# A change to a kernel

A Trainium2 kernel in raw Bass. Each change is traced through the code before it is run; then its result is given, and at the end why.

## The inputs

From the reference program:

~~~python
kernel_name = 'mk_audio_tower_d1_tok_audfeat512_r4_da5b27'
~~~

The reference program's inputs, by name, type and shape:

~~~text
x: float32 [32, 750, 128]
L0_tok_W: float32 [2048, 128]
L0_tok_b: float32 [128]
L0_tok_gamma: float32 [128]
L0_tok_beta: float32 [128]
L0_attn_gamma: float32 [128]
L0_attn_w_qkv: float32 [128, 1536]
L0_attn_b_qkv: float32 [1536]
L0_attn_w_a: float32 [128, 512]
L0_attn_b_a: float32 [512]
L0_attn_w_out: float32 [512, 128]
L0_attn_b_out: float32 [128]
L0_ffn_router_w: float32 [16, 128]
L0_ffn_router_b: float32 [16]
L0_ffn_w1: float32 [16, 512, 128]
L0_ffn_b1: float32 [16, 512]
L0_ffn_w2: float32 [16, 128, 512]
L0_ffn_b2: float32 [16, 128]
~~~

## The kernel

This version passes the check below. Parts that the changes do not touch are left out, as marked.

~~~python
from contextlib import ExitStack
import concourse.bass as bass
from concourse import mybir
F32 = mybir.dt.float32
F32R = mybir.dt.float32r
U32 = mybir.dt.uint32
I32 = mybir.dt.int32
ALU = mybir.AluOpType
ACT = mybir.ActivationFunctionType
AX_X = mybir.AxisListType.X
BATCH, SEQ, D = 32, 750, 128
TOKEN_SIZE, STRIDE = 16, 8
WIN = (SEQ - TOKEN_SIZE) // STRIDE + 1
CELLS = WIN + TOKEN_SIZE // STRIDE - 1
HALVES = TOKEN_SIZE // STRIDE
HEADS, DH = 8, 64
INNER = HEADS * DH
CHUNKS = INNER // 128
EXPERTS, FF = 16, 512
FFC = FF // 128
TOKENS = BATCH * WIN
GB = 4
GROUPS = BATCH // GB
GT = GB * WIN
BLOCK = 128
CAP = TOKENS + BLOCK
CAP += -CAP % BLOCK
BLOCKS = (2 * TOKENS + EXPERTS * (BLOCK - 1)) // BLOCK
# ... lines 29 to 31 left out
EPS = 1e-5
LOG_CAP = 87.3
SCALE = DH ** -0.5
# ... lines 35 to 41 stand in the diff
ROWS_COLS = 0
for _name, _n in (("gamma", D), ("beta", D), ("b_out", D), ("b_v", INNER), ("router_b", GB * EXPERTS)):
    ROWS[_name] = (ROWS_COLS, _n)
    ROWS_COLS += _n
COLS = {}
COLS_COLS = 0
for _name, _n in (("tok_b", 1), ("attn_gamma", 1), ("b_q", CHUNKS), ("b_k", CHUNKS), ("b_a", CHUNKS),
                  ("b1", EXPERTS * FFC), ("router_w", EXPERTS)):
# ... lines 50 to 55 left out
def at(n, size=1):
    return bass.ds(n, size) if not isinstance(n, int) else slice(n, n + size)
def build(nc, x, tok_w, proj_w, out_w, w1, w2, b2, consts, rows, cols, block_nos, out):
    ctx = ExitStack()
    phase_1 = ExitStack()
    phase_2 = ExitStack()
    phase_3 = ExitStack()
    def sb(name, shape, dt=F32, stack=ctx):
        return stack.enter_context(nc.sbuf_tensor(name, shape, dt))
    def sem(name):
        return ctx.enter_context(nc.semaphore(name))
    with ctx:
# ... lines 68 to 70 left out
        def const_of(name, p=128):
            a, n = CONST[name]
            return const[0:p, a:a + n]
        def row_of(name):
            a, n = ROWS[name]
            return row[:, a:a + n]
# ... lines 77 to 84 left out
        h_all = sb("h_all", [WIN, BATCH * D])
        pad = sb("pad", [128, ROW])
        running = sb("running", [WIN, GB + 1, EXPERTS])
# ... lines 88 to 116 left out
        growth = [sb(f"growth{u}", [128, GT], stack=phase_2) for u in range(2)]
        log_growth = sb("log_growth", [128, GB, WIN + 1], stack=phase_2)
        log_sum = sb("log_sum", [128, GB, WIN + 1], stack=phase_2)
        a_cum = [sb(f"a_cum{u}", [128, GB, WIN], stack=phase_2) for u in range(2)]
        a_inv = [sb(f"a_inv{u}", [128, GB, WIN], stack=phase_2) for u in range(2)]
        kb = [sb(f"kb{u}", [128, GT], stack=phase_2) for u in range(2)]
        qT = [sb(f"qT{u}", [128, GT], stack=phase_2) for u in range(2)]
        kT = [sb(f"kT{u}", [128, GT], stack=phase_2) for u in range(2)]
        attnT = [sb(f"attnT{u}", [WIN, 2, GT], stack=phase_2) for u in range(2)]
        xv_hi = [sb(f"xv_hi{u}", [128, GT], F32R, phase_2) for u in range(2)]
        xv_lo = [sb(f"xv_lo{u}", [128, GT], F32R, phase_2) for u in range(2)]
        v = [sb(f"v{u}", [WIN, GB, INNER], stack=phase_2) for u in range(2)]
        oT = [sb(f"oT{c}", [128, GT], stack=phase_2) for c in range(CHUNKS)]
        stat3 = sb("stat3", [WIN, GB, 6], stack=phase_2)
# ... lines 131 to 136 stand in the diff
        top_logit = sb("top_logit", [WIN, GB], stack=phase_2)
        shifted = sb("shifted", [WIN, GB, EXPERTS], stack=phase_2)
        expd = sb("expd", [WIN, GB, EXPERTS], stack=phase_2)
        exp_sum = sb("exp_sum", [WIN, GB], stack=phase_2)
        exp_rec = sb("exp_rec", [WIN, GB], stack=phase_2)
        probs = sb("probs", [WIN, GB, EXPERTS], stack=phase_2)
        top8 = sb("top8", [WIN, GB, 8], stack=phase_2)
        top8_at = sb("top8_at", [WIN, GB, 8], U32, phase_2)
        top8_atf = sb("top8_atf", [WIN, GB, 8], stack=phase_2)
        chosen = sb("chosen", [WIN, 2, GB, EXPERTS], stack=phase_2)
        both = sb("both", [WIN, GB, EXPERTS], stack=phase_2)
# ... lines 148 to 153 stand in the diff
        n_int = sb("n_int", [1, EXPERTS], I32, phase_3)
        tail_at = sb("tail_at", [1, EXPERTS], I32, phase_3)
        tail_f = sb("tail_f", [1, EXPERTS], stack=phase_3)
# ... lines 157 to 179 left out
        bank = [ctx.enter_context(nc.psum_tensor(f"bank{i}", [128, 512], F32)) for i in range(8)]
# ... lines 181 to 184 left out
        const_in = sem("const_in")
# ... lines 186 to 195 left out
        placed_done = sem("placed_done")
# ... lines 197 to 209 left out
        t2_done = sem("t2_done")
        a_done = sem("a_done")
        e_done = sem("e_done")
# ... lines 213 to 234 stand in the diff
        w1_done = sem("w1_done")
        hidden_ps = sem("hidden_ps")
        hidden_done = sem("hidden_done")
# ... lines 238 to 247 left out
        clip_done = sem("clip_done")
        scan_done = sem("scan_done")
        cum_done = sem("cum_done")
# ... lines 251 to 256 stand in the diff
        pad_done = sem("pad_done")
        running_done = sem("running_done")
        stat1_done = sem("stat1_done")
# ... lines 260 to 262 left out
        mv2_done = sem("mv2_done")
        base2_done = sem("base2_done")
        root2_done = sem("root2_done")
        length_done = sem("length_done")
        guarded_done = sem("guarded_done")
        inverse_done = sem("inverse_done")
# ... lines 269 to 278 stand in the diff
        probs_done = sem("probs_done")
        top8_done = sem("top8_done")
# ... lines 281 to 291 stand in the diff
        nb_f_done = sem("nb_f_done")
        nb_end_done = sem("nb_end_done")
        past_done = sem("past_done")
# ... lines 295 to 300 left out
        blk_t_done = sem("blk_t_done")
        yg_done = sem("yg_done")
        sum_done2 = sem("sum_done2")
# ... lines 304 to 309 stand in the diff
        xv_in = (xv_in0, xv_in1)
        xb_in = [sem(f"xb_in{u}") for u in range(SLOTS)]
        y_out = [sem(f"y_out{u}") for u in range(SLOTS)]
        y_in = [sem(f"y_in{k}") for k in range(OUT_STEPS)]
# ... lines 314 to 320 stand in the diff
        b1_all = col[:, COLS["b1"][0]:COLS["b1"][0] + EXPERTS * FFC]
        router_w = col[:, COLS["router_w"][0]:COLS["router_w"][0] + EXPERTS]
        def by_row(a):
            return a.rearrange("p (b d) -> p b d", b=GB)
        def each_row(name):
            return row_of(name).unsqueeze(1).to_broadcast([WIN, GB, D])
# ... lines 327 to 363 left out
        def has_group(role, lag):
            return 0 <= role - lag < GROUPS
        def has_unit(role, c, lag):
            return 0 <= CHUNKS * role + c - lag < CHUNKS * GROUPS
# ... lines 368 to 435 left out
        def _(pe):
# ... lines 437 to 442 left out
            def step(g, u, role):
                def windows(t, r, half):
                    return t[:].rearrange("p (r b n) -> p r b n", r=STRIDE, b=GB)[:, r, :, half:half + WIN]
                def main(r0, r1):
                    for r in range(r0, r1):
                        for half in range(HALVES):
                            w = slice((half * STRIDE + r) * D, (half * STRIDE + r + 1) * D)
                            mm = split_matmul(bank[u][:, 0:GT], tw_hi[:, w], tw_lo[:, w], windows(x_hi[u], r, half),
# ... lines 451 to 459 left out
                if has_group(role, 1):
# ... lines 461 to 463 left out
                    for b in range(GB):
                        mm = pe.transpose(bank[2][0:WIN, b * D:(b + 1) * D], geluT[1 - u][:, b * WIN:(b + 1) * WIN], ident)
                    mm.then_inc(t1_done, 1)
                if has_group(role, 0):
                    main(2, 5)
                if has_group(role, 3):
                    pe.wait_ge(xs_done, g - 2)
                    for b in range(GB):
                        mm = pe.transpose(bank[3][:, b * WIN:(b + 1) * WIN], xs[1 - u][:, b * D:(b + 1) * D], ident_w)
                    mm.then_inc(t2_done, 1)
# ... lines 474 to 479 left out
            def project_a(g, c):
                project(bank[0], 3 * INNER + c * 128, g).then_inc(a_done, 1)
            def project_v(u, b):
# ... lines 483 to 486 left out
                pe.matmul(bank[5][0:WIN, :], xv_hi[u][:, t], pw_lo[:, w], start=False, stop=True).then_inc(v_done, 1)
# ... lines 488 to 496 left out
                project_v(0, 1)
            def unit(g, u, role, c):
                n = g * CHUNKS + c
# ... lines 500 to 517 stand in the diff
                    if has_unit(role, c, 2):
                        pe.wait_ge(attn_done, n * 2 - 2)
                    for hd in range(2):
                        f = slice(hd * DH, (hd + 1) * DH)
                        for b in range(GB):
                            t = slice(b * WIN, (b + 1) * WIN)
# ... lines 524 to 543 stand in the diff
                        pe.wait_ge(oT_done, n - 2)
                    if c == 2:
                        pe.wait_ge(vT_done, (g + 1) * GB)
                    w = u if c >= 2 else 1 - u
                    for hd in range(2):
                        h0 = (2 * ((c + 2) % CHUNKS) + hd) * DH
                        for b in range(GB):
                            t = slice(b * WIN, (b + 1) * WIN)
                            mm = pe.matmul(bank[2][hd * DH:(hd + 1) * DH, t], v[w][:, b, h0:h0 + DH],
# ... lines 553 to 567 stand in the diff
                        for k in range(CHUNKS):
                            mm = pe.matmul(bank[3][0:WIN, b * D:(b + 1) * D], oT[k][:, b * WIN:(b + 1) * WIN],
                                           ow[:, k * D:(k + 1) * D], start=k == 0, stop=k == CHUNKS - 1)
                    mm.then_inc(proj_done, 1)
            tokenizer_and_attention(pe, step, start, unit)
            def turn_block(j, slot):
                pe.transpose(bank[slot % 2][:, 0:BLOCK], xb[slot][:, 0:D], ident).then_inc(xT_ps, 1)
# ... lines 575 to 577 left out
            def block_step(j, slot, role):
# ... lines 579 to 584 left out
                if has_block(role, 0):
                    pe.wait_ge(xT_done, j + 1)
                    pe.wait_ge(w1_done, j + 1)
                    for f in range(FFC):
                        mm = pe.matmul(bank[4 + slot % 2][:, f * BLOCK:(f + 1) * BLOCK], w1_blk[slot % 2][:, f * 128:(f + 1) * 128],
                                       xbT[slot % 2][:], start=True, stop=True)
                    mm.then_inc(hidden_ps, 1)
                if has_block(role, 1):
# ... lines 593 to 597 left out
                    for f in range(FFC):
                        mm = pe.matmul(bank[6 + p][:, 0:D], hT[p][:, f, :], w2_all[:, bass.ds(e * FF + f * D, D)],
                                       start=f == 0, stop=f == FFC - 1)
                    mm.then_inc(y_ps, 1)
            expert_steps(pe, block_step)
        @block.scalar
        def _(act):
            act.preload_act_table_set("gelu_and_others")
            def split_hi(g, u):
                act.activation(x_hi[u][:], x_raw[u][:], ACT.Copy).then_inc(hi_done, 1)
            act.wait_ge(tw_in, 16)
            act.activation(tw_hi[:], tw_raw[:], ACT.Copy).then_inc(tw_hi_done, 1)
# ... lines 610 to 616 left out
            def step(g, u, role):
                if has_group(role, 1):
# ... lines 619 to 621 left out
                    act.activation(geluT[1 - u][:], bank[1 - u][:, 0:GT], ACT.Gelu, bias=col_of("tok_b")).then_inc(gelu_done, 1)
# ... lines 623 to 625 left out
                if has_group(role, 1):
# ... lines 627 to 629 left out
                    for b in range(GB):
                        ins = act.activation(normed[1 - u][:, b * D:(b + 1) * D], bank[2][0:WIN, b * D:(b + 1) * D], ACT.Identity,
                                             bias=shift1[:, b:b + 1], scale=rstd1[:, b:b + 1])
                    ins.then_inc(normed_done, 1)
                if has_group(role, 3):
                    act.wait_ge(t2_done, g - 2)
                    act.activation(xsT_hi[:, at((g - 3) * GT, GT)], bank[3][:, 0:GT], ACT.Copy).then_inc(xsT_hi_done, 1)
            def exp_minus_a(c, k, reused):
# ... lines 638 to 640 left out
                act.activation(growth[c % 2][:], bank[0][:, 0:GT], ACT.Exp, bias=neg_b_a[:, c:c + 1], scale=-1.0).then_inc(e_done, 1)
# ... lines 642 to 647 left out
            def cumulate(c, k, reused):
                act.wait_ge(scan_done, k + 1)
                if reused:
                    act.wait_ge(qT_done, k - 1)
                    act.wait_ge(kT_done, k - 1)
                act.activation(a_cum[c % 2][:], log_sum[:, :, 1:WIN + 1], ACT.Exp, scale=-1.0).then_inc(cum_done, 1)
                act.activation(a_inv[c % 2][:], log_sum[:, :, 1:WIN + 1], ACT.Exp).then_inc(inv_done, 1)
            def start():
                act.preload_act_table_set("natural_log_exp_and_others")
                act.wait_ge(main_done, GROUPS)
# ... lines 658 to 662 left out
                cumulate(0, 0, False)
            def unit(g, u, role, c):
# ... lines 665 to 670 stand in the diff
                        act.wait_ge(proj_done, g)
                    act.activation(oT[(c + 1) % CHUNKS][:], bank[2][:, 0:GT], ACT.Copy).then_inc(oT_done, 1)
                if has_unit(role, c, -2):
                    exp_minus_a((c + 2) % CHUNKS, n + 2, True)
                if has_unit(role, c, -1):
                    cumulate((c + 1) % CHUNKS, n + 1, has_unit(role, c, 1))
                if has_unit(role, c, 0):
                    act.wait_ge(k_done, n + 1)
                    if has_unit(role, c, 2):
# ... lines 680 to 685 stand in the diff
                if c == 3 and has_group(role, 2):
                    act.wait_ge(shifted_done, g - 1)
                    act.activation(expd[:], shifted[:], ACT.Exp).then_inc(exp_done, 1)
# ... lines 689 to 691 left out
            def block_step(j, slot, role):
                if has_block(role, 0):
                    p = slot % 2
                    e = act.value_load(blk_expert[0:1, at(j)], min_val=0, max_val=EXPERTS - 1)
                    act.wait_ge(hidden_ps, j + 1)
                    for f in range(FFC):
                        ins = act.activation(hT[p][:, f, :], bank[4 + p][:, f * BLOCK:(f + 1) * BLOCK], ACT.Gelu,
                                             bias=b1_all[:, bass.ds(e * FFC + f, 1)])
                    ins.then_inc(hidden_done, 1)
            expert_steps(act, block_step)
        @block.vector
        def _(dve):
            dve.memset(pad[:], 0.0).then_inc(pad_done, 1)
            dve.memset(running[:], 0.0).then_inc(running_done, 1)
            dve.wait_ge(pad_done, 1)
            dve.memset(pad[:, D:D + 1].bitcast(U32), NO_ROW).then_inc(pad_done, 1)
            def split_lo(g, u):
                dve.tensor_tensor(x_lo[u][:, X_SPLIT:], x_raw[u][:, X_SPLIT:], x_hi[u][:, X_SPLIT:].bitcast(F32),
                                  ALU.subtract).then_inc(lo_v_done, 1)
            dve.wait_ge(tw_hi_done, 1)
            dve.tensor_tensor(tw_lo[:], tw_raw[:], tw_hi[:].bitcast(F32), ALU.subtract).then_inc(tw_done, 1)
# ... lines 713 to 717 left out
            dve.wait_ge(const_in, 48)
            dve.tensor_scalar(pw_raw[:], pw_raw[:], col_of("attn_gamma"), None, ALU.mult).then_inc(pw_scaled, 1)
            dve.tensor_scalar(neg_b_a[:], b_a, -1.0, None, ALU.mult).then_inc(neg_b_done, 1)
            dve.wait_ge(pw_hi_done, 1)
            dve.tensor_tensor(pw_lo[:], pw_raw[:], pw_hi[:].bitcast(F32), ALU.subtract).then_inc(pw_done, 1)
            def step(g, u, role):
                if has_group(role, 1):
                    dve.wait_ge(t1_done, g)
                    for b in range(GB):
                        ins = dve.bn_stats(stat1[:, b, :], bank[2][0:WIN, b * D:(b + 1) * D])
                    ins.then_inc(stat1_done, 1)
                    dve.wait_ge(const_in, 48)
                    dve.wait_ge(stat1_done, g)
                    for b in range(GB):
                        ins = dve.bn_aggr(mv1[:, b, :], stat1[:, b, :])
# ... lines 733 to 736 left out
                if has_group(role, 2):
                    dve.wait_ge(h_done, g - 1)
                    for b in range(GB):
                        ins = dve.bn_stats(stat2[:, b, :], h_all[:, at((g - 2) * (GB * D) + b * D, D)])
# ... lines 741 to 743 left out
                    for b in range(GB):
                        ins = dve.bn_aggr(mv2[:, u, b, :], stat2[:, b, :])
# ... lines 746 to 748 left out
                    dve.tensor_scalar(base2[:, GB:2 * GB], mv2[:, u, :, 1], float(D), None, ALU.mult).then_inc(base2_done, 1)
# ... lines 750 to 752 left out
                if has_group(role, 3):
                    dve.wait_ge(xsT_hi_done, g - 2)
                    t = at((g - 3) * GT, GT)
                    dve.tensor_tensor(xsT_lo[:, t], bank[3][:, 0:GT], xsT_hi[:, t].bitcast(F32), ALU.subtract).then_inc(xsT_done, 1)
                if has_group(role, 2):
                    dve.wait_ge(root2_done, g - 1)
                    dve.tensor_tensor(norm2[:, 0, :], root2[:, 0:GB], root2[:, GB:2 * GB], ALU.mult).then_inc(length_done, 1)
# ... lines 760 to 764 left out
                    dve.scalar_tensor_tensor(scale2[:], root2[:, 0:GB], float(D) ** 0.5, norm2[:, 2, :], ALU.mult,
                                             ALU.mult).then_inc(scale2_done, 1)
                    dve.wait_ge(scale2_done, g - 1)
                    for b in range(GB):
                        ins = dve.tensor_scalar(xs[u][:, b * D:(b + 1) * D], h_all[:, at((g - 2) * (GB * D) + b * D, D)],
                                                mv2[:, u, b, 0:1], scale2[:, b:b + 1], ALU.subtract, ALU.mult)
                    ins.then_inc(xs_done, 1)
            def clip(c, k):
                dve.wait_ge(e_done, k + 1)
                dve.tensor_scalar(growth[c % 2][:], growth[c % 2][:], 1.0, 1e10, ALU.add, ALU.min).then_inc(clip_done, 1)
            def scan(k, reused):
# ... lines 776 to 778 left out
                dve.tensor_tensor_scan(log_sum[:].rearrange("p b i -> p (b i)"), log_growth[:].rearrange("p b i -> p (b i)"),
                                       const_of("log_cap"), 0.0, ALU.add, ALU.min).then_inc(scan_done, 1)
            def store_v(w, b, count):
                dve.wait_ge(v_done, count)
                dve.tensor_tensor(v[w][:, b, :], bank[5][0:WIN, :], row_of("b_v"), ALU.add).then_inc(vT_done, 1)
            def start():
                dve.wait_ge(main_done, GROUPS)
# ... lines 786 to 788 left out
                scan(0, False)
                store_v(0, 0, 1)
# ... lines 791 to 796 stand in the diff
                    dve.wait_ge(q_done, n + 1)
# ... lines 798 to 803 stand in the diff
                    dve.wait_ge(sim_done, n * 2 - 1 + hd)
                    if hd == 0 and has_unit(role, c, 3):
                        dve.wait_ge(av_done, n - 2)
                    dve.tensor_tensor(attnT[(c + 1) % 2][:, hd, :], bank[6 + hd][0:WIN, 0:GT], causal,
                                      ALU.mult).then_inc(attn_done, 1)
                if has_unit(role, c, 1):
                    mask(0)
                if has_unit(role, c, 0):
                    dve.wait_ge(kb_done, n + 1)
                    dve.wait_ge(inv_done, n + 1)
                    dve.scalar_tensor_tensor(kT[c % 2][:], a_inv[c % 2][:].rearrange("p b i -> p (b i)"), 1e8,
# ... lines 815 to 830 stand in the diff
                dve.wait_ge(proj_done, g)
                dve.wait_ge(hb_done, g)
                h = at((g - 1) * (GB * D), GB * D)
                dve.tensor_tensor(h_all[:, h], bank[3][0:WIN, :], h_all[:, h], ALU.add).then_inc(h2_done, 1)
                dve.wait_ge(const_in, 48)
                dve.wait_ge(h2_done, g)
# ... lines 837 to 921 stand in the diff
            dve.wait_ge(n_int_done, 1)
            dve.tensor_scalar(nb_int[:], n_int[:], BLOCK.bit_length() - 1, None, ALU.arith_shift_right).then_inc(nb_int_done, 1)
# ... lines 924 to 926 left out
            dve.tensor_tensor_scan(nb_end[:], nb_f[:], zero16[:], 0.0, ALU.add, ALU.add).then_inc(nb_end_done, 1)
# ... lines 928 to 932 left out
            dve.tensor_tensor(past_nb[:], past[:], nb_f[:].unsqueeze(1).to_broadcast([1, BLOCKS, EXPERTS]),
                              ALU.mult).then_inc(past_nb_done, 1)
            dve.tensor_reduce(blk_e[:], past[:], AX_X, ALU.add).then_inc(blk_e_done, 1)
            dve.wait_ge(past_nb_done, 1)
            dve.tensor_reduce(blk_s[:], past_nb[:], AX_X, ALU.add).then_inc(blk_s_done, 1)
            dve.wait_ge(blk_e_done, 1)
            dve.tensor_scalar(blk_expert[:], blk_e[:], float(EXPERTS - 1), None, ALU.min).then_inc(blk_expert_done, 1)
            dve.wait_ge(blk_s_done, 1)
            dve.tensor_tensor(blk_r[:], block_no[:, :, 0], blk_s[:], ALU.subtract).then_inc(blk_r_done, 1)
            dve.tensor_scalar(blk_q[:], blk_e[:], float(CAP), None, ALU.mult).then_inc(blk_q_done, 1)
            dve.wait_ge(blk_q_done, 1)
            dve.scalar_tensor_tensor(blk_t[:], blk_r[:], float(BLOCK), blk_q[:], ALU.mult, ALU.add).then_inc(blk_t_done, 1)
            dve.wait_ge(blk_t_done, 1)
            dve.tensor_scalar(blk_row[:], blk_t[:], float(DUMMY), None, ALU.min).then_inc(table_done, 1)
            dve.wait_ge(table_done, 1)
            dve.wait_ge(experts_in, 48)
            def prepare(j, p):
# ... lines 950 to 952 left out
                dve.tensor_copy(xbT[p][:], bank[p][:, 0:BLOCK]).then_inc(xT_done, 1)
            prepare(0, 0)
            def block_step(j, slot, role):
# ... lines 956 to 959 left out
                if has_block(role, 1):
# ... lines 961 to 963 left out
                    dve.tensor_tensor(yb[p][:], bank[6 + p][:, 0:D], b2_all[:, bass.ds(e * D, D)], ALU.add).then_inc(yb_done, 1)
# ... lines 965 to 967 left out
            for k in range(OUT_STEPS):
# ... lines 969 to 971 left out
                dve.tensor_tensor(f1, f1, f2, ALU.add).then_inc(sum_done2, 1)
                dve.wait_ge(sum_done2, k + 1)
                dve.tensor_tensor(f1, f1, h, ALU.add).then_inc(out_ready, 1)
        @block.gpsimd
        def _(pool):
            def split_lo(g, u):
                pool.tensor_tensor(x_lo[u][:, 0:X_SPLIT], x_raw[u][:, 0:X_SPLIT], x_hi[u][:, 0:X_SPLIT].bitcast(F32),
                                   ALU.subtract).then_inc(lo_p_done, 1)
# ... lines 980 to 983 left out
            pool.wait_ge(const_in, 48)
            pool.wait_ge(pad_done, 2)
            half = BLOCK // 2
            for u in range(2):
                pool.dma_start(sorted_rows[DUMMY + u * half:DUMMY + (u + 1) * half, :], pad[u * half:(u + 1) * half, :]).then_inc(scattered[u], 16)
            def step(g, u, role):
                if has_group(role, 1):
# ... lines 991 to 993 left out
                    pool.tensor_tensor(rstd1[:], var1[:], power[:, 0:GB], ALU.pow).then_inc(rstd1_done, 1)
                    pool.wait_ge(rstd1_done, g)
                    pool.tensor_tensor(shift1[:], neg_mean1[:], rstd1[:], ALU.mult).then_inc(shift1_done, 1)
                if has_group(role, 2):
                    pool.wait_ge(base2_done, g - 1)
                    pool.tensor_tensor(root2[:], base2[:], power, ALU.pow).then_inc(root2_done, 1)
# ... lines 1000 to 1002 left out
                if has_group(role, 1):
                    pool.wait_ge(normed_done, g)
                    pool.tensor_tensor(by_row(scaled[:]), by_row(normed[1 - u][:]), each_row("gamma"), ALU.mult).then_inc(scaled_done, 1)
                    pool.wait_ge(scaled_done, g)
                    pool.tensor_tensor(by_row(h_all[:, at((g - 1) * (GB * D), GB * D)]), by_row(scaled[:]), each_row("beta"), ALU.add).then_inc(h_done, 1)
            def scatter(g, u, batches):
                for b in batches:
                    for t in range(2):
# ... lines 1011 to 1033 stand in the diff
                    last = (slot - 1) % SLOTS
                    pool.wait_ge(yg_done, j)
                    pool.sem_inc(pool_go, 1)
                    pool.indirect_dma_start(results, bass.IndirectOffsetOnAxis(ap=xb[last][:, D:D + 1].bitcast(U32), axis=0),
                                            yg[last][:], None, bounds_check=NO_ROW - 1, oob_is_err=False).then_inc(y_out[last], 16)
            expert_steps(pool, block_step)
def shape_constants(np):
    f = np.float32
    i = np.arange(WIN)
    parts = {
        "ident": np.eye(128),
        "causal": np.tile(np.where(i[None, :] >= i[:, None], SCALE, 0.0), (1, GB)),
        "before": (i[:, None] < i[None, :]).astype(f),
        "ones": np.ones((WIN, WIN)),
        "log_cap": np.tile(np.where(np.arange(WIN + 1) == 0, 0.0, LOG_CAP), (128, GB)),
        "first_row": np.tile(np.arange(EXPERTS) * CAP, (128, GB)),
# ... lines 1050 to 1055 stand in the diff
    for name, a in parts.items():
        out[:a.shape[0], CONST[name][0]:CONST[name][0] + a.shape[1]] = a
    return out
def kernel(x, L0_tok_W, L0_tok_b, L0_tok_gamma, L0_tok_beta, L0_attn_gamma, L0_attn_w_qkv, L0_attn_b_qkv, L0_attn_w_a,
           L0_attn_b_a, L0_attn_w_out, L0_attn_b_out, L0_ffn_router_w, L0_ffn_router_b, L0_ffn_w1, L0_ffn_b1, L0_ffn_w2, L0_ffn_b2):
    import numpy as np
    import concourse.bacc as bacc
    from concourse.bass_utils import run_bass_kernel_spmd
    def repeated(a, n):
        return np.broadcast_to(np.asarray(a).reshape(1, -1), (n, np.asarray(a).size))
    def columns(a):
        return np.asarray(a).reshape(-1, 128).T
    used = np.asarray(x)[:, :CELLS * STRIDE].reshape(GROUPS, GB, CELLS, STRIDE, D)
# ... lines 1069 to 1097 left out
~~~

## The check

Each version is built for the chip and then run in the instruction-level simulator with its race detector on. The run must end, and the outputs must be finite and agree with the reference within bounds. A version can fail by a data race, a semaphore race, a deadlock, NaN or inf, wrong values, a read of memory that it has not written, or a refusal by the build. The simulator fills memory that was never written with NaN and refuses most reads of bytes that still belong to an earlier tile.

## Change 1, to the kernel above

~~~diff
--- before.py
+++ after.py
@@ -35,7 +35,8 @@
 CONST = {}
 CONST_COLS = 0
 for _name, _n in (("ident", 128), ("causal", GT), ("before", WIN), ("ones", WIN), ("log_cap", GB * (WIN + 1)),
-                  ("first_row", GB * EXPERTS), ("expert", GB * EXPERTS), ("result_row", 2 * GB), ("power", 8)):
+                  ("first_row", GB * EXPERTS), ("expert", GB * EXPERTS), ("result_row", 2 * GB),
+                  ("group_tokens", 2 * GB), ("power", 8)):
     CONST[_name] = (CONST_COLS, _n)
     CONST_COLS += _n
 ROWS = {}
@@ -131,6 +132,9 @@
         mv3 = sb("mv3", [WIN, GB, 2], stack=phase_2)
         var3 = sb("var3", [WIN, GB], stack=phase_2)
         rstd3 = sb("rstd3", [WIN, GB], stack=phase_2)
+        neg_mean3 = sb("neg_mean3", [WIN, GB], stack=phase_2)
+        shift3 = sb("shift3", [WIN, GB], stack=phase_2)
+        counts = sb("counts", [WIN, 2, GB, EXPERTS], stack=phase_2)
         xm = [sb(f"xm{u}", [WIN, 2, GB, ROW], stack=phase_2) for u in range(2)]
         xmT = sb("xmT", [128, GT], stack=phase_2)
         logits = sb("logits", [WIN, GB, EXPERTS], stack=phase_2)
@@ -148,6 +152,9 @@
         rank = sb("rank", [WIN, GB, EXPERTS], stack=phase_2)
         ranked = sb("ranked", [WIN, GB, EXPERTS], stack=phase_2)
         place = sb("place", [WIN, 2, GB, EXPERTS], stack=phase_2)
+        place_8 = sb("place_8", [WIN, 2 * GB, 8], stack=phase_2)
+        place_4 = sb("place_4", [WIN, 2 * GB, 4], stack=phase_2)
+        place_2 = sb("place_2", [WIN, 2 * GB, 2], stack=phase_2)
         place_f = sb("place_f", [WIN, 2 * GB], stack=phase_2)
         place_u = [sb(f"place_u{u}", [WIN, 2 * GB], U32, phase_2) for u in range(2)]
         phase_2.close()
@@ -213,22 +220,22 @@
         xv_in0 = sem("xv_in0")
         vT_done = sem("vT_done")
         qT_done = sem("qT_done")
+        xmT_done = sem("xmT_done")
+        router_ps = sem("router_ps")
+        logits_done = sem("logits_done")
         q_done = sem("q_done")
         kb_done = sem("kb_done")
         k_done = sem("k_done")
-        xm_done = sem("xm_done")
-        xmT_ps = sem("xmT_ps")
         kT_done = sem("kT_done")
         attn_done = sem("attn_done")
         sim_done = sem("sim_done")
         both_done = sem("both_done")
+        oT_done = sem("oT_done")
+        prefix_ps = sem("prefix_ps")
+        av_done = sem("av_done")
+        xm_done = sem("xm_done")
         h2_done = sem("h2_done")
-        prefix_ps = sem("prefix_ps")
-        oT_done = sem("oT_done")
-        av_done = sem("av_done")
-        xmT_done = sem("xmT_done")
-        router_ps = sem("router_ps")
-        logits_done = sem("logits_done")
+        xmT_ps = sem("xmT_ps")
         proj_done = sem("proj_done")
         xT_ps = sem("xT_ps")
         xT_done = sem("xT_done")
@@ -251,6 +258,8 @@
         inv_done = sem("inv_done")
         neg_b_done = sem("neg_b_done")
         log_start_done = sem("log_start_done")
+        counts_done = sem("counts_done")
+        shift3_done = sem("shift3_done")
         xm_twice = sem("xm_twice")
         shifted_done = sem("shifted_done")
         exp_done = sem("exp_done")
@@ -269,10 +278,9 @@
         scale2_done = sem("scale2_done")
         hb_done = sem("hb_done")
         stat3_done = sem("stat3_done")
+        dve_go = sem("dve_go")
         mv3_done = sem("mv3_done")
         var3_done = sem("var3_done")
-        rstd3_done = sem("rstd3_done")
-        dest_done = sem("dest_done")
         top_logit_done = sem("top_logit_done")
         sum_done = sem("sum_done")
         rec_done = sem("rec_done")
@@ -281,11 +289,8 @@
         top8_at_done = sem("top8_at_done")
         gates_done = sem("gates_done")
         top8_atf_done = sem("top8_atf_done")
+        place_done = sem("place_done")
         chosen_done = sem("chosen_done")
-        rank_done = sem("rank_done")
-        ranked_done = sem("ranked_done")
-        place_done = sem("place_done")
-        place_f_done = sem("place_f_done")
         tail_f_done = sem("tail_f_done")
         n_int_done = sem("n_int_done")
         nb_int_done = sem("nb_int_done")
@@ -304,6 +309,14 @@
         rstd1_done = sem("rstd1_done")
         scaled_done = sem("scaled_done")
         pool_go = sem("pool_go")
+        rank_done = sem("rank_done")
+        ranked_done = sem("ranked_done")
+        place_8_done = sem("place_8_done")
+        place_4_done = sem("place_4_done")
+        place_2_done = sem("place_2_done")
+        place_f_done = sem("place_f_done")
+        rstd3_done = sem("rstd3_done")
+        dest_done = sem("dest_done")
         xv_in1 = sem("xv_in1")
         x_in = (x_in0, x_in1)
         scattered = (scattered0, scattered1)
@@ -314,7 +327,8 @@
         ident_w = const[0:WIN, CONST["ident"][0]:CONST["ident"][0] + WIN]
         causal = const_of("causal", WIN)
         power = const_of("power", WIN)
-        result_row = const_of("result_row", WIN)
+        result_row = const_of("result_row", WIN).rearrange("p (t b) -> p t b", t=2)
+        group_tokens = const_of("group_tokens", WIN).rearrange("p (t b) -> p t b", t=2)
         expert_no = const_of("expert", WIN).rearrange("p (b e) -> p b e", b=GB)
         first_row = const_of("first_row", WIN).rearrange("p (b e) -> p b e", b=GB)
         b_a = col[:, COLS["b_a"][0]:COLS["b_a"][0] + CHUNKS]
@@ -500,18 +514,22 @@
                 if has_unit(role, c, -2):
                     pe.wait_ge(e_done, n + 2)
                     project_a(g if c + 2 < CHUNKS else g + 1, (c + 2) % CHUNKS)
+                if c == 3 and has_group(role, 2):
+                    pe.wait_ge(qT_done, n if has_unit(role, c, 1) else GROUPS * CHUNKS)
+                    pe.wait_ge(xmT_done, g - 1)
+                    for b in range(GB):
+                        mm = pe.matmul(bank[1][0:WIN, GT + b * EXPERTS:GT + (b + 1) * EXPERTS], xmT[:, b * WIN:(b + 1) * WIN],
+                                       router_w, start=True, stop=True)
+                    mm.then_inc(router_ps, 1)
                 if has_unit(role, c, 0):
                     if has_unit(role, c, 1):
                         pe.wait_ge(qT_done, n)
+                    if c == 0 and has_group(role, 3):
+                        pe.wait_ge(logits_done, g - 2)
                     project(bank[1], c * 128, g).then_inc(q_done, 1)
                     if has_unit(role, c, 1):
                         pe.wait_ge(kb_done, n)
                     project(bank[4], INNER + c * 128, g).then_inc(k_done, 1)
-                if c == 1 and has_group(role, 2):
-                    pe.wait_ge(xm_done, g - 1)
-                    for b in range(GB):
-                        mm = pe.transpose(bank[3][:, b * WIN:(b + 1) * WIN], xm[u][:, 0, b, 0:D], ident_w)
-                    mm.then_inc(xmT_ps, 1)
                 if has_unit(role, c, 1):
                     pe.wait_ge(qT_done, n)
                     pe.wait_ge(kT_done, n)
@@ -524,20 +542,19 @@
                             mm = pe.matmul(bank[6 + hd][0:WIN, t], kT[(c + 1) % 2][f, t], qT[(c + 1) % 2][f, t],
                                            start=True, stop=True)
                         mm.then_inc(sim_done, 1)
-                if c == 0 and has_group(role, 3):
-                    pe.wait_ge(both_done, g - 2)
-                    if has_group(role, 2):
-                        pe.wait_ge(h2_done, g - 1)
-                    m = both[:].rearrange("p b e -> p (b e)")
-                    pe.matmul(bank[3][0:WIN, 0:GB * EXPERTS], const_of("before", WIN), m, start=True, stop=True)
-                    pe.matmul(bank[3][0:WIN, 256:256 + GB * EXPERTS], const_of("ones", WIN), m, start=True,
-                              stop=True).then_inc(prefix_ps, 1)
                 if has_unit(role, c, -2) and (c + 2) // CHUNKS + role < GROUPS:
                     pe.wait_ge(vT_done, n + 2)
                     w = u if c < 2 else 1 - u
                     if c == 2:
                         pe.wait_ge(xv_in[w], g * 16 + (48 if u else 32))
                     project_v(w, (c + 2) % CHUNKS)
+                if c == 1 and has_group(role, 3):
+                    pe.wait_ge(both_done, g - 2)
+                    pe.wait_ge(oT_done, n - 2 if has_unit(role, c, 3) else GROUPS * CHUNKS)
+                    m = both[:].rearrange("p b e -> p (b e)")
+                    pe.matmul(bank[2][0:WIN, GT:GT + GB * EXPERTS], const_of("before", WIN), m, start=True, stop=True)
+                    pe.matmul(bank[2][0:WIN, GT + GB * EXPERTS:GT + 2 * GB * EXPERTS], const_of("ones", WIN), m, start=True,
+                              stop=True).then_inc(prefix_ps, 1)
                 if has_unit(role, c, 2):
                     pe.wait_ge(attn_done, n * 2 - 2)
                     if has_unit(role, c, 3):
@@ -553,15 +570,15 @@
                                            attnT[c % 2][:, hd, t], start=True, stop=True)
                     mm.then_inc(av_done, 1)
                 if c == 1 and has_group(role, 2):
-                    pe.wait_ge(xmT_done, g - 1)
+                    pe.wait_ge(xm_done, g - 1)
+                    pe.wait_ge(h2_done, g - 1)
                     for b in range(GB):
-                        mm = pe.matmul(bank[3][0:WIN, b * EXPERTS:(b + 1) * EXPERTS], xmT[:, b * WIN:(b + 1) * WIN],
-                                       router_w, start=True, stop=True)
-                    mm.then_inc(router_ps, 1)
+                        mm = pe.transpose(bank[3][:, b * WIN:(b + 1) * WIN], xm[u][:, 0, b, 0:D], ident_w)
+                    mm.then_inc(xmT_ps, 1)
                 if c == 2 and has_group(role, 1):
                     pe.wait_ge(oT_done, g * CHUNKS)
                     if has_group(role, 2):
-                        pe.wait_ge(logits_done, g - 1)
+                        pe.wait_ge(xmT_done, g - 1)
                     if role == 1:
                         pe.wait_ge(ow_in, 16)
                     for b in range(GB):
@@ -665,6 +682,12 @@
                 n = g * CHUNKS + c
                 if has_unit(role, c, -1):
                     log((c + 1) % CHUNKS, n + 1, True)
+                if c == 2 and has_group(role, 3):
+                    act.wait_ge(prefix_ps, g - 2)
+                    if has_unit(role, c, 3):
+                        act.wait_ge(av_done, n - 2)
+                    act.activation(counts[:].rearrange("p t b e -> p (t b e)"), bank[2][0:WIN, GT:GT + 2 * GB * EXPERTS],
+                                   ACT.Copy).then_inc(counts_done, 1)
                 if has_unit(role, c, 3):
                     act.wait_ge(av_done, n - 2)
                     if c == 3 and has_group(role, 1):
@@ -680,6 +703,14 @@
                         act.wait_ge(kT_done, n - 1)
                     act.activation(kb[c % 2][:], bank[4][:, 0:GT], ACT.Identity, bias=col_of("b_k", c)).then_inc(kb_done, 1)
                 if c == 1 and has_group(role, 2):
+                    act.wait_ge(shift3_done, g - 1)
+                    if has_group(role, 3):
+                        act.wait_ge(scattered[u], (g - u - 2) * (GB * 16) + 16)
+                    for b in range(GB):
+                        ins = act.activation(xm[u][:, 0, b, 0:D], h_all[:, at((g - 2) * (GB * D) + b * D, D)], ACT.Identity,
+                                             bias=shift3[:, b:b + 1], scale=rstd3[:, b:b + 1])
+                    ins.then_inc(xm_done, 1)
+                if c == 2 and has_group(role, 2):
                     act.wait_ge(xmT_ps, g - 1)
                     act.activation(xmT[:], bank[3][:, 0:GT], ACT.Copy).then_inc(xmT_done, 1)
                     act.activation(xm[u][:, 1, :, 0:D], xm[u][:, 0, :, 0:D], ACT.Copy).then_inc(xm_twice, 1)
@@ -791,6 +822,10 @@
                 store_v(0, 1, 2)
             def unit(g, u, role, c):
                 n = g * CHUNKS + c
+                if c == 0 and has_group(role, 3):
+                    choose(g, u)
+                if c == 0 and has_group(role, 2):
+                    statistics_3(g)
                 if has_unit(role, c, -1):
                     scan(n + 1, True)
                 if has_unit(role, c, 0):
@@ -798,6 +833,8 @@
                     dve.wait_ge(cum_done, n + 1)
                     dve.scalar_tensor_tensor(qT[c % 2][:], bank[1][:, 0:GT], col_of("b_q", c),
                                              a_cum[c % 2][:].rearrange("p b i -> p (b i)"), ALU.add, ALU.mult).then_inc(qT_done, 1)
+                if c == 3 and has_group(role, 2):
+                    router_logits(g, role)
                 if has_unit(role, c, -2):
                     clip((c + 2) % CHUNKS, n + 2)
                 def mask(hd):
@@ -815,16 +852,8 @@
                                              kb[c % 2][:], ALU.min, ALU.mult).then_inc(kT_done, 1)
                 if has_unit(role, c, 1):
                     mask(1)
-                if c == 0 and has_group(role, 3):
-                    sort_group(g, u)
                 if has_unit(role, c, -2) and (c + 2) // CHUNKS + role < GROUPS:
                     store_v(u if c < 2 else 1 - u, (c + 2) % CHUNKS, n + 3)
-                if c == 0 and has_group(role, 2):
-                    norm_3(g, u, role)
-                if c == 2 and has_group(role, 2):
-                    router_logits(g)
-                if c == 3 and has_group(role, 2):
-                    choose(g, u)
                 if c == 3 and has_group(role, 1):
                     residual(g)
             def residual(g):
@@ -837,85 +866,56 @@
                 for b in range(GB):
                     ins = dve.bn_stats(stat3[:, b, :], h_all[:, at((g - 1) * (GB * D) + b * D, D)])
                 ins.then_inc(stat3_done, 1)
-                dve.wait_ge(const_in, 48)
-                dve.wait_ge(stat3_done, g)
+            def statistics_3(g):
+                dve.wait_ge(stat3_done, g - 1)
+                dve.sem_inc(dve_go, 1)
                 for b in range(GB):
                     ins = dve.bn_aggr(mv3[:, b, :], stat3[:, b, :])
                 ins.then_inc(mv3_done, 1)
-                dve.wait_ge(mv3_done, g)
+                dve.wait_ge(mv3_done, g - 1)
+                dve.tensor_scalar(neg_mean3[:], mv3[:, :, 0], -1.0, None, ALU.mult)
                 dve.tensor_scalar(var3[:], mv3[:, :, 1], EPS, None, ALU.add).then_inc(var3_done, 1)
-            def norm_3(g, u, role):
-                dve.wait_ge(rstd3_done, g - 1)
-                if has_group(role, 3):
-                    dve.wait_ge(scattered[u], (g - u - 2) * (GB * 16) + 16)
-                for b in range(GB):
-                    ins = dve.tensor_scalar(xm[u][:, 0, b, 0:D], h_all[:, at((g - 2) * (GB * D) + b * D, D)],
-                                            mv3[:, b, 0:1], rstd3[:, b:b + 1], ALU.subtract, ALU.mult)
-                ins.then_inc(xm_done, 1)
-                dve.tensor_scalar(xm[u][:, :, :, D].bitcast(U32), result_row, 1.0, None, ALU.mult).then_inc(dest_done, 1)
-                dve.wait_ge(dest_done, g * 2 - 3)
-                dve.tensor_scalar(result_row, result_row, float(GT), None, ALU.add).then_inc(dest_done, 1)
-                dve.wait_ge(dest_done, g * 2 - 2)
-            def router_logits(g):
+            def router_logits(g, role):
                 dve.wait_ge(router_ps, g - 1)
-                dve.tensor_tensor(logits[:].rearrange("p b e -> p (b e)"), bank[3][0:WIN, 0:GB * EXPERTS], row_of("router_b"),
+                if has_group(role, 0):
+                    dve.wait_ge(q_done, (g + 1) * CHUNKS)
+                dve.tensor_tensor(logits[:].rearrange("p b e -> p (b e)"), bank[1][0:WIN, GT:GT + GB * EXPERTS], row_of("router_b"),
                                   ALU.add).then_inc(logits_done, 1)
                 dve.wait_ge(logits_done, g - 1)
                 dve.tensor_reduce(top_logit[:], logits[:], AX_X, ALU.max).then_inc(top_logit_done, 1)
                 dve.wait_ge(top_logit_done, g - 1)
                 dve.tensor_tensor(shifted[:], logits[:], spread(top_logit[:]), ALU.subtract).then_inc(shifted_done, 1)
             def choose(g, u):
-                dve.wait_ge(exp_done, g - 1)
+                dve.wait_ge(exp_done, g - 2)
                 dve.tensor_reduce(exp_sum[:], expd[:], AX_X, ALU.add).then_inc(sum_done, 1)
-                dve.wait_ge(sum_done, g - 1)
+                dve.wait_ge(sum_done, g - 2)
                 dve.reciprocal(exp_rec[:], exp_sum[:]).then_inc(rec_done, 1)
-                dve.wait_ge(rec_done, g - 1)
+                dve.wait_ge(rec_done, g - 2)
                 dve.tensor_tensor(probs[:], expd[:], spread(exp_rec[:]), ALU.mult).then_inc(probs_done, 1)
                 dve.wait_ge(const_in, 48)
-                dve.wait_ge(probs_done, g - 1)
+                dve.wait_ge(probs_done, g - 2)
                 for b in range(GB):
                     ins = dve.max(top8[:, b, :], probs[:, b, :])
                 ins.then_inc(top8_done, 1)
                 dve.wait_ge(const_in, 48)
-                dve.wait_ge(top8_done, g - 1)
+                dve.wait_ge(top8_done, g - 2)
                 for b in range(GB):
                     ins = dve.max_index(top8_at[:, b, :], top8[:, b, :], probs[:, b, :])
                 ins.then_inc(top8_at_done, 1)
-                dve.tensor_copy(xm[u][:, :, :, D + 1], top8[:, :, 0:2].rearrange("p b t -> p t b")).then_inc(gates_done, 1)
-                dve.wait_ge(top8_at_done, g - 1)
+                dve.tensor_copy(xm[1 - u][:, :, :, D + 1], top8[:, :, 0:2].rearrange("p b t -> p t b")).then_inc(gates_done, 1)
+                dve.wait_ge(top8_at_done, g - 2)
                 dve.tensor_copy(top8_atf[:], top8_at[:]).then_inc(top8_atf_done, 1)
-                dve.wait_ge(top8_atf_done, g - 1)
+                dve.wait_ge(top8_atf_done, g - 2)
+                dve.wait_ge(place_done, g - 2)
                 for t in range(2):
                     ins = dve.tensor_tensor(chosen[:, t], expert_no, spread(top8_atf[:, :, t]), ALU.is_equal)
                 ins.then_inc(chosen_done, 1)
-                dve.wait_ge(chosen_done, g - 1)
-                dve.tensor_tensor(both[:], chosen[:, 0], chosen[:, 1], ALU.add).then_inc(both_done, 1)
-            def sort_group(g, u):
-                dve.wait_ge(prefix_ps, g - 2)
-                dve.wait_ge(running_done, (g - 3) * (GB + 1) + 1)
-                dve.tensor_copy(running[:, 0, :], running[:, GB, :]).then_inc(running_done, 1)
-                for b in range(GB):
-                    dve.wait_ge(running_done, (g - 3) * (GB + 1) + 2 + b)
-                    dve.tensor_tensor(running[:, b + 1, :], bank[3][0:WIN, 256 + b * EXPERTS:256 + (b + 1) * EXPERTS],
-                                      running[:, b, :], ALU.add).then_inc(running_done, 1)
-                dve.tensor_tensor(rank[:], bank[3][0:WIN, 0:GB * EXPERTS].rearrange("p (b e) -> p b e", b=GB),
-                                  running[:, 0:GB, :], ALU.add).then_inc(rank_done, 1)
-                dve.wait_ge(rank_done, g - 2)
-                dve.tensor_tensor(ranked[:], rank[:], first_row, ALU.add).then_inc(ranked_done, 1)
-                dve.wait_ge(ranked_done, g - 2)
-                for t in range(2):
-                    ins = dve.tensor_tensor(place[:, t], chosen[:, t], ranked[:], ALU.mult)
-                ins.then_inc(place_done, 1)
-                dve.wait_ge(place_done, g - 2)
-                dve.tensor_reduce(place_f[:], place[:].rearrange("p t b e -> p (t b) e"), AX_X, ALU.add).then_inc(place_f_done, 1)
-                dve.wait_ge(place_f_done, g - 2)
-                dve.tensor_copy(place_u[1 - u][:], place_f[:]).then_inc(placed_done, 1)
             tokenizer_and_attention(dve, step, start, unit)
             dve.wait_ge(running_done, GROUPS * (GB + 1) + 1)
             dve.wait_ge(placed_done, GROUPS)
-            counts = running[0:1, GB, :]
-            dve.tensor_tensor(tail_f[:], counts, first_row[0:1, 0, :], ALU.add).then_inc(tail_f_done, 1)
-            dve.tensor_scalar(n_int[:], counts, float(BLOCK - 1), None, ALU.add).then_inc(n_int_done, 1)
+            in_all = running[0:1, GB, :]
+            dve.tensor_tensor(tail_f[:], in_all, first_row[0:1, 0, :], ALU.add).then_inc(tail_f_done, 1)
+            dve.tensor_scalar(n_int[:], in_all, float(BLOCK - 1), None, ALU.add).then_inc(n_int_done, 1)
             dve.memset(zero16[:], 0.0)
             dve.wait_ge(tail_f_done, 1)
             dve.tensor_copy(tail_at[:], tail_f[:]).then_inc(tail_done, 1)
@@ -1011,23 +1011,63 @@
                         pool.indirect_dma_start(sorted_rows, bass.IndirectOffsetOnAxis(ap=place_u[1 - u][:, t * GB + b:t * GB + b + 1], axis=0),
                                                 xm[1 - u][:, t, b, :], None).then_inc(scattered[1 - u], 16)
             def start():
-                pass
+                pool.sem_inc(place_done, 1)
+            def sort_group(g, u, role):
+                pool.wait_ge(counts_done, g - 2)
+                pool.wait_ge(running_done, (g - 3) * (GB + 1) + 1)
+                pool.sem_inc(pool_go, 1)
+                pool.tensor_copy(running[:, 0, :], running[:, GB, :]).then_inc(running_done, 1)
+                for b in range(GB):
+                    pool.wait_ge(running_done, (g - 3) * (GB + 1) + 2 + b)
+                    pool.tensor_tensor(running[:, b + 1, :], counts[:, 1, b, :], running[:, b, :], ALU.add).then_inc(running_done, 1)
+                pool.tensor_tensor(rank[:], counts[:, 0], running[:, 0:GB, :], ALU.add).then_inc(rank_done, 1)
+                pool.wait_ge(rank_done, g - 2)
+                pool.tensor_tensor(ranked[:], rank[:], first_row, ALU.add).then_inc(ranked_done, 1)
+                pool.wait_ge(ranked_done, g - 2)
+                for t in range(2):
+                    ins = pool.tensor_tensor(place[:, t], chosen[:, t], ranked[:], ALU.mult)
+                ins.then_inc(place_done, 1)
+                pool.wait_ge(place_done, g - 1)
+                p = place[:].rearrange("p t b e -> p (t b) e")
+                pool.tensor_tensor(place_8[:], p[:, :, 0:8], p[:, :, 8:16], ALU.add).then_inc(place_8_done, 1)
+                pool.wait_ge(place_8_done, g - 2)
+                pool.tensor_tensor(place_4[:], place_8[:, :, 0:4], place_8[:, :, 4:8], ALU.add).then_inc(place_4_done, 1)
+                pool.wait_ge(place_4_done, g - 2)
+                pool.tensor_tensor(place_2[:], place_4[:, :, 0:2], place_4[:, :, 2:4], ALU.add).then_inc(place_2_done, 1)
+                pool.wait_ge(place_2_done, g - 2)
+                pool.tensor_tensor(place_f[:], place_2[:, :, 0], place_2[:, :, 1], ALU.add).then_inc(place_f_done, 1)
+                pool.wait_ge(place_f_done, g - 2)
+                pool.sem_inc(pool_go, 1)
+                pool.tensor_copy(place_u[1 - u][:], place_f[:]).then_inc(placed_done, 1)
             def unit(g, u, role, c):
+                if c == 0 and has_group(role, 3):
+                    pool.wait_ge(chosen_done, g - 2)
+                    pool.tensor_tensor(both[:], chosen[:, 0], chosen[:, 1], ALU.add).then_inc(both_done, 1)
+                if c == 0 and has_group(role, 2):
+                    pool.wait_ge(var3_done, g - 1)
+                    pool.tensor_tensor(rstd3[:], var3[:], power[:, 0:GB], ALU.pow).then_inc(rstd3_done, 1)
+                    pool.wait_ge(rstd3_done, g - 1)
+                    pool.tensor_tensor(shift3[:], neg_mean3[:], rstd3[:], ALU.mult).then_inc(shift3_done, 1)
                 if c == 0 and has_group(role, 0):
                     h = by_row(h_all[:, at(g * (GB * D), GB * D)])
-                    pool.wait_ge(mv2_done, GROUPS) if role == 0 else None
                     pool.tensor_tensor(h, h, each_row("b_out"), ALU.add).then_inc(hb_done, 1)
-                if c == 3 and has_group(role, 1):
-                    pool.wait_ge(var3_done, g)
-                    pool.tensor_tensor(rstd3[:], var3[:], power[:, 0:GB], ALU.pow).then_inc(rstd3_done, 1)
-                if c in (1, 2) and has_group(role, 3):
-                    if c == 1:
-                        pool.wait_ge(placed_done, g - 2)
-                        pool.wait_ge(gates_done, g - 2)
-                        pool.wait_ge(dest_done, g * 2 - 4)
-                        pool.wait_ge(xm_twice, g - 2)
+                if c == 1 and has_group(role, 2):
+                    if has_group(role, 3):
+                        pool.wait_ge(scattered[u], (g - u - 2) * (GB * 16) + 16)
                         pool.sem_inc(pool_go, 1)
-                    scatter(g, u, range(2 * c - 2, 2 * c))
+                    pool.tensor_copy(xm[u][:, :, :, D].bitcast(U32), result_row).then_inc(dest_done, 1)
+                    pool.wait_ge(dest_done, g * 2 - 3)
+                    pool.tensor_tensor(result_row, result_row, group_tokens, ALU.add).then_inc(dest_done, 1)
+                    pool.wait_ge(dest_done, g * 2 - 2)
+                if c == 2 and has_group(role, 3):
+                    sort_group(g, u, role)
+                    pool.wait_ge(placed_done, g - 2)
+                    pool.wait_ge(gates_done, g - 2)
+                    pool.wait_ge(dest_done, g * 2 - 4)
+                    pool.wait_ge(xm_twice, g - 2)
+                    pool.sem_inc(pool_go, 1)
+                if c >= 2 and has_group(role, 3):
+                    scatter(g, u, range(2 * c - 4, 2 * c - 2))
             tokenizer_and_attention(pool, step, start, unit)
             def block_step(j, slot, role):
                 if has_block(role, 1):
@@ -1050,6 +1090,7 @@
         "expert": np.tile(np.arange(EXPERTS), (128, GB)),
         "result_row": (np.arange(2)[None, :, None] * TOKENS + np.arange(GB)[None, None, :] * WIN
                        + np.arange(128)[:, None, None]).reshape(128, 2 * GB),
+        "group_tokens": np.full((128, 2 * GB), GT),
         "power": np.tile(np.repeat([-0.5, 0.5], GB), (128, 1)),
     }
     out = np.zeros((128, CONST_COLS), f)
~~~

### Trace

1. Hunks in order.
 - Constants: `group_tokens`, 8 columns, added before `power`.
 - Buffers: `neg_mean3`, `shift3`, `counts`, `place_8`, `place_4`, `place_2`, about 1 KB per partition.
 - Semaphores: many reordered; new are `counts_done`, `shift3_done`, `dve_go`, `place_8_done`, `place_4_done`, `place_2_done`.
 - Views: `result_row` becomes `p t b`; `group_tokens` likewise.
 - PE: the router matmul moves to c 3 in bank 1 columns 368..431; the `xm` transpose goes later in c 1; the prefix matmuls move to c 1 in bank 2 columns 368..495; the projection waits `xmT_done`.
 - ACT: `counts` copy at c 2, `xm` normalisation at c 1, `xmT` at c 2.
 - DVE: `choose` moves to c 0 of the next role, `statistics_3` is split from `residual`, `router_logits` moves to c 3, `norm_3` and `sort_group` leave.
 - Pool: gains `both`, `shift3`, destination rows, `sort_group`; scatter moves to c 2 and 3; the `mv2_done` wait goes.
 - Host: `group_tokens` filled with GT.

2. Sizes. WIN = 92, GT = 368, GROUPS = 8. Router output ends at column 432, prefix at 368 + 128 = 496; both are inside a 512-column bank. `counts` is 2·4·16 = 128 columns, with t = 0 the `before` product and t = 1 the `ones` product, as the sort indexes them.

3. Bank 1. Does the router write meet a DVE read? At role g, c 3, n = 4g+3, PE waits `qT_done` n, so unit n-1 has been read. In role 8, `has_unit(8,3,1)` tests 34 and fails, so the wait is 32, the total. DVE reads the logits after `router_ps` g-1 and `q_done` (g+1)·4 = n+1, so PE's q projection of the same unit has finished. The next bank 1 write, role g+1 c 0, waits `logits_done` (g+1)-2 = g-1. In role 8 no projection runs; its router waits `xmT_done` 7, which comes through `xm_done`, `shift3_done` and `var3_done` 7, and DVE issues that var3 after role 7's `router_logits`. Closed.

4. Bank 2. Prefix at c 1, n = 4g+1, waits `oT_done` n-2, ACT's last read of the bank. The attention product of that unit then overwrites only columns 0..367. Its start flag clears bits over the bank, not data, as the Trainium skill's PSUM page states, so the prefix values stay. ACT reads them at unit n+1 after `prefix_ps` g-2 and `av_done` (n+1)-2 = n-1, the count from unit n. PE's product at unit n+1 waits `oT_done` n-1, issued on ACT after the counts copy. In role 8, c 2: n = 34, `av_done` 32, the total. In role 9, prefix waits 32, and role 8's copy precedes that thirty-second oT. Role 10's prefix needs `both_done` 8, hence choose(10), `place_done` 8, and sort(9), which waited `counts_done` 7. Closed.

5. Bank 3. The transpose at c 1 waits `h2_done` g-1, the residual read of role g-1. ACT drains it at c 2; the projection at c 2 waits `xmT_done` g-1; the residual reads after `proj_done` g. In role 2 the counts are 1, 1 and 2. In role 9 there is no projection and `h2_done` 8 is met. Closed.

6. Is dropping `pool.wait_ge(mv2_done, GROUPS)` a race on `h_all`? Pool adds `b_out` to group 0 in role 0. In the last step with lag 2 (g = 9) Pool already waited `base2_done` g-1 = 8. DVE issues base2 of group 7 after its `bn_stats` of all groups and after the `xs` reads of groups 0..6. The skill's PSUM page calls the VectorE queue strict FIFO. Group 7's xs read precedes the attention chain that Pool waits on from role 2 through `var3_done`. The wait was redundant.

7. Statistics chain. `stat3_done` reaches g-1 in role g-1's residual; `statistics_3(g)` waits g-1. `neg_mean3` carries no increment; `var3_done` is on the next DVE instruction. VectorE is FIFO and does not start the next op before its pipe drains (the VectorE page), so `var3_done` follows it. Pool waits `var3_done`, then `rstd3_done`, before `shift3`. Can `neg_mean3` be overwritten while Pool reads? At role 3 choose(3) comes first and waits `exp_done` 1, which goes back through logits, `xmT`, `xm_done` 1 and `shift3_done` 1. The same chain guards `rstd3` and `shift3`, which Pool rewrites after `chosen_done` and `var3_done`. No race.

8. `place_done` has two kinds of increment. Pool's `start` gives 1. choose(3) waits 1; sort(3) makes it 2 and waits g-1 = 2; choose(4) waits 2; the last, choose(10), waits 8 and sort(10) makes 9. Every increment is Pool's, in sequence, so no other can meet a wait early. choose(4) overwrites `chosen` only after sort(3) read it.

9. `running_done`: DVE's memset gives 1; sort(3) waits 1, then 2, 3, 4, 5, 6 by its own five operations; sort(4) starts at 6; sort(10) ends at 41, DVE's final wait. `rank` reads slots 0..3, and the b = 3 wait covers slot 3. The skill's GPSIMD warning on cross-core reads does not bite: each operation reads its own partitions, and dependent ones wait as well. The tree 16→8→4→2→1 adds at most one nonzero integer below 49152, exact in fp32, and `place_u` is U32.

10. `xm` slots. In role 4, u = 0, the wait is (4-0-2)·64+16 = 144: the pad's 16 and group 0's eight scatters. In role 3, u = 1, it is 16; in role 9, u = 1, it is 6·64+16 = 400, the pad and groups 1, 3, 5. ACT and Pool both wait before writing columns 0:D and D; DVE's gate column follows through `xm_done`. `xm_twice` reads ACT's own output after `xmT_ps`, which needed `xm_done`. `place_u[1-u]` is rewritten at role g after role g-1's Pool wait covered group g-5. `dest_done`: 1 and 2 in role 2; the scatter at role 3 asks 2. Closed.

11. New WARs. `counts` is rewritten at role g+1 after `prefix_ps`, needing `both` on Pool, issued behind sort(g) and held by choose's `place_done` wait. `both` is rewritten after choose(g+1), which needs sort(g), `counts_done` and so the prefix read. `expd` is rewritten after `shifted_done` g, behind choose(g+1) on DVE.

12. Deadlock? Within role g: choose (DVE c 0) needs role g-1 only; `both` and `shift3` (Pool c 0) need choose and statistics; ACT `xm` and PE prefix (c 1) need these; ACT c 2 needs PE c 1; Pool sort needs ACT c 2; PE projection c 2 needs ACT c 2, whose earlier instructions need only `a_done`, `k_done` and scan, all issued ahead; the router at c 3 needs ACT c 2 and DVE c 2. No edge runs back. The scatter now needs c = 3 in role 10; the driver `tokenizer_and_attention` is left out, and the `has_unit` guards fit a full sweep of four.

13. Legality. Pool touches only SBUF: `counts` is the evacuated copy, so PSUM is avoided. Identity with per-partition bias and scale is the form the passing `normed` uses, though rounding differs slightly from subtract then multiply. `group_tokens` lies in `const`, which Pool waited for.

14. Weighing: no failing line is found. The riskiest new access is ACT's read of bank 2 beside the attention product, closed by `act.wait_ge(av_done, n - 2)` and, after it, PE's `oT_done` wait. The remaining doubts are the unseen driver and routing near ties. The forecast is a pass.

Verdict before the run: it passes the check (chance of passing: 84 in 100).

### Result

The version passed the check.

## Why change 1 passed

A near version failed with a data race:

~~~text
RaceCondition: Single-core race (core 0)
WRITE(chosen) without proper synchronization with prior op READ(chosen) which is Pool instruction #76, but this WRITE is only synchronized with Pool instructions through #65.
Prior Instruction I-6377 :  PL TensorTensor wait:S[ranked_done]>=R[Pool_tmp_6314] out=[dt.float32@place_set:[[128, 92], [1, 64]]] in=[dt.float32@chosen_set:[[128, 92], [1, 64]], dt.float32@ranked_set:[[64, 92], [1, 64]]] op=AluOpType.mult 
[cut]
~~~

From that version to this one:

~~~diff
--- before.py
+++ after.py
@@ -290,4 +290,5 @@
         gates_done = sem("gates_done")
         top8_atf_done = sem("top8_atf_done")
+        place_done = sem("place_done")
         chosen_done = sem("chosen_done")
         tail_f_done = sem("tail_f_done")
@@ -311,5 +312,4 @@
         rank_done = sem("rank_done")
         ranked_done = sem("ranked_done")
-        place_done = sem("place_done")
         place_8_done = sem("place_8_done")
         place_4_done = sem("place_4_done")
@@ -907,4 +907,5 @@
                 dve.tensor_copy(top8_atf[:], top8_at[:]).then_inc(top8_atf_done, 1)
                 dve.wait_ge(top8_atf_done, g - 2)
+                dve.wait_ge(place_done, g - 2)
                 for t in range(2):
                     ins = dve.tensor_tensor(chosen[:, t], expert_no, spread(top8_atf[:, :, t]), ALU.is_equal)
@@ -1011,5 +1012,5 @@
                                                 xm[1 - u][:, t, b, :], None).then_inc(scattered[1 - u], 16)
             def start():
-                pass
+                pool.sem_inc(place_done, 1)
             def sort_group(g, u, role):
                 pool.wait_ge(counts_done, g - 2)
@@ -1027,5 +1028,5 @@
                     ins = pool.tensor_tensor(place[:, t], chosen[:, t], ranked[:], ALU.mult)
                 ins.then_inc(place_done, 1)
-                pool.wait_ge(place_done, g - 2)
+                pool.wait_ge(place_done, g - 1)
                 p = place[:].rearrange("p t b e -> p (t b) e")
                 pool.tensor_tensor(place_8[:], p[:, :, 0:8], p[:, :, 8:16], ALU.add).then_inc(place_8_done, 1)
~~~

The place most easily broken is the reuse of `chosen`. DVE writes it in `choose`, and Pool now reads it twice: for `both` at c 0, and in `pool.tensor_tensor(place[:, t], chosen[:, t], ranked[:], ALU.mult)` at c 2. The next role's `choose` overwrites it.

`dve.wait_ge(place_done, g - 2)` before that write keeps it right. Pool's `sem_inc(place_done, 1)` in `start` seeds the count at 1, so choose(3) passes. sort(3) raises it to 2, and choose(4) waits 2. The last waits are choose(10) at 8 and sort(10) at 9. `pool.wait_ge(place_done, g - 1)` is the same count shifted by the seed.

The near version had neither the seed nor DVE's wait. Its message names WRITE(chosen) against the Pool multiply, Pool instruction #76, with the write ordered only through #65. Likely DVE knew Pool only through the `shift3_done` → `xm_done` → logits → `exp_done` chain, which starts at c 0, before the sort at c 2. The message does not say what #65 is.

The deciding rule, that a write must be ordered after an earlier read by another engine, comes from the message; the counts come from the code. The chip result is not run.

The trace in hindsight. The forecast was right. Step 8 decided it, with the counts 1, 2, 8 and 9; step 14 named bank 2 as the riskiest place instead.

Step 7 is false in "does not start the next op before its pipe drains": the VectorE page says a next op that is not held starts earlier. The pass shows the checker accepts `var3_done` as covering `neg_mean3`.

Step 9 is false in "waits 1, then 2, 3, 4, 5, 6": sort(3) waits 1 to 5; 6 is reached by its last addition and first waited for by sort(4).

Step 12 is false in "need only `a_done`, `k_done` and scan": ACT also waits `prefix_ps` and `av_done` before `xmT` at c 2. It also rested on the left-out driver. The pass settles that no deadlock occurs and that the rounding in step 13 stays within bounds.

To carry over. When the reader of a reused buffer moves to another engine and a later place in the loop, check that the next overwrite waits for that last read, and recount a seeded semaphore at every wait on it.
